# Final combine of the routed expert outputs: gather order, buffers laid over the weight slots, expert ordering within a token, and sharing of the last addition

A Trainium2 kernel in raw Bass, reviewed for correctness before it was run.

## The reference

~~~python
import numpy as np
import jax
import jax.numpy as jnp
def _softmax(x, axis=-1):
    return jax.nn.softmax(x, axis=axis)
def _gelu(x):
    return jax.nn.gelu(x, approximate=True)
def _silu(x):
    return jax.nn.silu(x)
def _sigmoid(x):
    return jax.nn.sigmoid(x)
def _layernorm(x, axis=-1, eps=1e-05):
    m = jnp.mean(x, axis=axis, keepdims=True)
    v = jnp.var(x, axis=axis, keepdims=True)
    return (x - m) / jnp.sqrt(v + eps)
def _scatter_add(tgt, idx, src, axis=0):
    return tgt.at[idx].add(src)
def _segment_sum(src, seg, n):
    return jax.ops.segment_sum(src, seg, n)
kernel_name = 'mk_adaln_d1_jaxref_r4_555c22'
def setup_inputs(seed: int=0):
    np.random.seed(seed)
    _w = jnp.asarray
    def _L0_attn_setup():
        import jax, jax.numpy as jnp
        import numpy as np
        N_HEADS = 16
        D_HEAD = 128
        D_MODEL = 512
        MAXLEN = 512
        key = jax.random.key(seed)
        ks = jax.random.split(key, 9)
        b, t = (2, 512)
        hd = N_HEADS * D_HEAD
        init = 0.02
        return {'x': jax.random.normal(ks[0], (b, t, D_MODEL), dtype=jnp.float32), 'Wq': jax.random.normal(ks[1], (D_MODEL, hd), dtype=jnp.float32) * init, 'bq': jnp.zeros((hd,), dtype=jnp.float32), 'Wk': jax.random.normal(ks[2], (D_MODEL, hd), dtype=jnp.float32) * init, 'bk': jnp.zeros((hd,), dtype=jnp.float32), 'Wv': jax.random.normal(ks[3], (D_MODEL, hd), dtype=jnp.float32) * init, 'bv': jnp.zeros((hd,), dtype=jnp.float32), 'Wo': jax.random.normal(ks[4], (hd, D_MODEL), dtype=jnp.float32) * init, 'bo': jnp.zeros((D_MODEL,), dtype=jnp.float32)}
    _L0_attn_in = _L0_attn_setup()
    def _L0_ffn_setup():
        import jax, jax.numpy as jnp
        import numpy as np
        B, S, H = (2, 256, 512)
        E, K, F = (8, 2, 352)
        N_SHARED = 2
        FS = F * N_SHARED
        ROUTED_SCALE = 1.0
        def _swiglu_mlp(x, wg, wu, wd):
            return jax.nn.silu(x @ wg.T) * (x @ wu.T) @ wd.T
        key = jax.random.key(seed)
        ks = jax.random.split(key, 8)
        def w(k, shape, fan_in):
            return jax.random.normal(k, shape, jnp.float32) * (1.0 / np.sqrt(fan_in))
        return {'hidden_states': jax.random.normal(ks[0], (B, S, H), jnp.float32), 'gate_weight': w(ks[1], (E, H), H), 'w_gate': w(ks[2], (E, F, H), H), 'w_up': w(ks[3], (E, F, H), H), 'w_down': w(ks[4], (E, H, F), F), 'sw_gate': w(ks[5], (FS, H), H), 'sw_up': w(ks[6], (FS, H), H), 'sw_down': w(ks[7], (H, FS), FS)}
    _L0_ffn_in = _L0_ffn_setup()
    _L0_c = _w((lambda *s: np.random.randn(*s).astype(np.float32) * 0.05)(4, 512))
    _L0_wmod = _w((lambda *s: np.random.randn(*s).astype(np.float32) * 0.05)(512, 6 * 512) * 512 ** (-0.5))
    _d = {'L0_attn_x': _L0_attn_in['x'], 'L0_attn_Wq': _L0_attn_in['Wq'], 'L0_attn_bq': _L0_attn_in['bq'], 'L0_attn_Wk': _L0_attn_in['Wk'], 'L0_attn_bk': _L0_attn_in['bk'], 'L0_attn_Wv': _L0_attn_in['Wv'], 'L0_attn_bv': _L0_attn_in['bv'], 'L0_attn_Wo': _L0_attn_in['Wo'], 'L0_attn_bo': _L0_attn_in['bo'], 'L0_ffn_gate_weight': _L0_ffn_in['gate_weight'], 'L0_ffn_w_gate': _L0_ffn_in['w_gate'], 'L0_ffn_w_up': _L0_ffn_in['w_up'], 'L0_ffn_w_down': _L0_ffn_in['w_down'], 'L0_ffn_sw_gate': _L0_ffn_in['sw_gate'], 'L0_ffn_sw_up': _L0_ffn_in['sw_up'], 'L0_ffn_sw_down': _L0_ffn_in['sw_down'], 'L0_c': _L0_c, 'L0_wmod': _L0_wmod}
    _x0 = _d['L0_attn_x']
    _d['L0_attn_x'] = jax.random.normal(jax.random.fold_in(jax.random.key(seed), 1), (4, 512, 512), dtype=_x0.dtype)
    del _x0
    return _d
def reference(L0_attn_x, L0_attn_Wq, L0_attn_bq, L0_attn_Wk, L0_attn_bk, L0_attn_Wv, L0_attn_bv, L0_attn_Wo, L0_attn_bo, L0_ffn_gate_weight, L0_ffn_w_gate, L0_ffn_w_up, L0_ffn_w_down, L0_ffn_sw_gate, L0_ffn_sw_up, L0_ffn_sw_down, L0_c, L0_wmod):
    def _L0_attn_ref(x, Wq, bq, Wk, bk, Wv, bv, Wo, bo):
        import jax, jax.numpy as jnp
        import numpy as np
        N_HEADS = 16
        D_HEAD = 128
        D_MODEL = 512
        MAXLEN = 512
        b, t, _ = x.shape
        h, dh = (N_HEADS, D_HEAD)
        scale = 1.0 / np.sqrt(dh).astype(np.float32)
        q = (x @ Wq + bq).reshape(b, h, t, dh)
        k = (x @ Wk + bk).reshape(b, t, h, dh).transpose(0, 2, 3, 1)
        v = (x @ Wv + bv).reshape(b, t, h, dh).transpose(0, 2, 1, 3)
        logits = jnp.einsum('bhtd,bhds->bhts', q, k) * scale
        mask = jnp.triu(jnp.full((t, t), -jnp.inf, dtype=x.dtype), k=1)
        weights = jax.nn.softmax(logits + mask, axis=-1)
        out = jnp.einsum('bhts,bhsd->bhtd', weights, v)
        out = out.transpose(0, 2, 1, 3).reshape(b, t, h * dh)
        return out @ Wo + bo
    def _L0_ffn_ref(hidden_states, gate_weight, w_gate, w_up, w_down, sw_gate, sw_up, sw_down):
        import jax, jax.numpy as jnp
        import numpy as np
        B, S, H = (2, 256, 512)
        E, K, F = (8, 2, 352)
        N_SHARED = 2
        FS = F * N_SHARED
        ROUTED_SCALE = 1.0
        def _swiglu_mlp(x, wg, wu, wd):
            return jax.nn.silu(x @ wg.T) * (x @ wu.T) @ wd.T
        b, s, h = hidden_states.shape
        x = hidden_states.reshape(-1, h)
        T = x.shape[0]
        logits = x.astype(jnp.float32) @ gate_weight.astype(jnp.float32).T
        scores = jax.nn.softmax(logits, axis=-1)
        topk_w, topk_idx = jax.lax.top_k(scores, K)
        topk_w = topk_w / (jnp.sum(topk_w, axis=-1, keepdims=True) + 1e-20)
        topk_w = topk_w * ROUTED_SCALE
        cw = jnp.zeros((T, E), jnp.float32).at[jnp.arange(T)[:, None], topk_idx].add(topk_w)
        g = jax.nn.silu(jnp.einsum('th,efh->tef', x, w_gate)) * jnp.einsum('th,efh->tef', x, w_up)
        expert_out = jnp.einsum('tef,ehf->teh', g, w_down)
        y = jnp.einsum('te,teh->th', cw, expert_out).reshape(b, s, h)
        y = y + _swiglu_mlp(x, sw_gate, sw_up, sw_down).reshape(b, s, h)
        return y
    x = L0_attn_x
    mod = (_silu(L0_c) @ L0_wmod).reshape(L0_c.shape[0], 6, 1, -1)
    sa, ca, ga, sb, cb, gb = (mod[:, 0], mod[:, 1], mod[:, 2], mod[:, 3], mod[:, 4], mod[:, 5])
    ga = (2 * (ga >= 0) - 1) * jnp.maximum(jnp.abs(ga), 0.25)
    gb = (2 * (gb >= 0) - 1) * jnp.maximum(jnp.abs(gb), 0.25)
    h = _layernorm(x, axis=-1) * (1 + ca) + sa
    x = x + ga * _L0_attn_ref(h, L0_attn_Wq, L0_attn_bq, L0_attn_Wk, L0_attn_bk, L0_attn_Wv, L0_attn_bv, L0_attn_Wo, L0_attn_bo)
    h = _layernorm(x, axis=-1) * (1 + cb) + sb
    x = x + gb * _L0_ffn_ref(h, L0_ffn_gate_weight, L0_ffn_w_gate, L0_ffn_w_up, L0_ffn_w_down, L0_ffn_sw_gate, L0_ffn_sw_up, L0_ffn_sw_down)
    return x
_drawn_inputs = setup_inputs
def setup_inputs(seed=0):
    import zlib
    import numpy as np
    out = dict(_drawn_inputs(seed))
    spreads = {'L0_attn_bq': (0.0, 0.8),
     'L0_attn_bk': (0.0, 0.8),
     'L0_attn_bv': (0.0, 0.309),
     'L0_attn_bo': (0.0, 0.29)}
    factors = {'L0_attn_Wq': 8.0, 'L0_attn_Wk': 8.0, 'L0_attn_Wv': 4.167}
    for name, (base, spread) in spreads.items():
        noise = np.random.default_rng([zlib.crc32(name.encode()), seed]).standard_normal(out[name].shape)
        drawn = base * np.exp(spread * noise) if base else spread * noise
        out[name] = jnp.asarray(drawn.astype(out[name].dtype))
    for name, factor in factors.items():
        out[name] = (out[name] * factor).astype(out[name].dtype)
    return out
~~~

## The kernel before

This version passed the check below.

Parts that the change does not touch are left out, as marked.

~~~python
from contextlib import ExitStack
import numpy as np
import concourse.bass as bass
from concourse import mybir
F32 = mybir.dt.float32
F32R = mybir.dt.float32r
I32 = mybir.dt.int32
U32 = mybir.dt.uint32
ALU = mybir.AluOpType
ACT = mybir.ActivationFunctionType
AX_X = mybir.AxisListType.X
P = 128
D = 512
DC = D // P
B = 4
T = 512
TT = T // P
NT = B * TT
N = B * T
H = 16
HP = H // 2
HD = H * P
NIT = HP * B
TRI = TT * (TT + 1) // 2 * P
E = 8
F = 352
FC = 3
FK = [P, P, F - 2 * P]
NX = E + 2
WG, WU, WD = 0, DC * F, 2 * DC * F
WE = 2 * DC * F + FC * D
NCH = 4 * NIT
CH = NX * WE // NCH
NSLOT = 2 * NT + E
NJ = 2 * NT + NSLOT
SCATTER_AT = NT + 6
SCALE = float(1.0 / np.sqrt(np.float32(P)))
MASKED = -(2.0 ** 100)
EPS = 1e-5
assert CH * NCH == NX * WE and NSLOT % HP == 0 and F == sum(FK)
ROW_AT = [r * (r + 1) // 2 * P for r in range(TT)]
PT_GROUPS = [[(0, 0)], [(1, 0), (3, (TT - 1) * P)], [(2, 0)]]
PT_AT = [0, T, 2 * T]
S_PARTS = [(0, 1), (2,), (3,)]
PT_LEN = [T, T, 2 * P]
COEFS = [("iota", NT * E), ("keep", E * NT), ("edges", E * NT), ("one_e", E), ("tiles", NSLOT * E),
         ("parity", E), ("even", E), ("odd", E), ("next", E), ("load_0", E), ("load_1", E)]
COEF_AT = {name: sum(w for _, w in COEFS[:i]) for i, (name, _) in enumerate(COEFS)}
COEF_W = sum(w for _, w in COEFS)
def coefficients():
    e, t, j = np.arange(E), np.arange(NT), np.arange(NSLOT)
    rows = {
        "iota": np.tile(e - E, NT),
        "keep": np.tile(t > 0, E),
        "edges": np.tile(P * t, E),
# ... lines 56 to 66 left out
def adaln_layer(nc, x, wq, bq, wk, bk, wv, bv, wo, bo, gate_t, wexp, c_t, wmod, ident_in, causal_in,
                tri_in, coef_in, out):
    ctx = ExitStack()
    with ctx:
        def sem(name):
            return ctx.enter_context(nc.semaphore(name))
        def sbuf(scope, name, shape, dt=F32):
            return scope.enter_context(nc.sbuf_tensor(name, shape, dt))
        def dram(name, shape, dt=F32):
            return nc.dram_tensor(name, shape, dt, kind="Internal").ap()
# ... lines 77 to 82 left out
        bank = [ctx.enter_context(nc.psum_tensor(f"bank{i}", [P, T], F32)) for i in range(8)]
# ... lines 84 to 167 left out
        lg = sbuf(s3, "lg", [P, NT, E])
        sc = sbuf(s3, "sc", [P, NT, E])
        ra = sbuf(s3, "ra", [P, NT, E])
        rb = sbuf(s3, "rb", [P, NT, E])
        oh1 = sbuf(s3, "oh1", [P, NT, E])
        oh2 = sbuf(s3, "oh2", [P, NT, E])
        hot = sbuf(s3, "hot", [P, NT, E])
        slot_base = sbuf(s3, "slot_base", [P, NT, E])
        cnt_et = sbuf(s3, "cnt_et", [P, E, NT])
        cum_et = sbuf(s3, "cum_et", [P, E, NT])
        over = sbuf(s3, "over", [P, E, NT])
        r1 = sbuf(s3, "r1", [P, 8, NT])
        e1 = sbuf(s3, "e1", [P, 4, E])
        top_w = sbuf(s3, "top_w", [P, 2, NT])
        pos_i = sbuf(s3, "pos_i", [P, 2, NT], U32)
        pos_r = sbuf(s3, "pos_r", [P, 2, NT], U32)
        j_le = sbuf(s3, "j_le", [P, NSLOT, E])
        j_eq = sbuf(s3, "j_eq", [P, NSLOT, E])
        j_t = sbuf(s3, "j_t", [P, NSLOT, E])
        j_f = sbuf(s3, "j_f", [P, 6, NSLOT])
        tab = sbuf(s3, "tab", [P, 6, NSLOT], I32)
        s34 = ExitStack()
        w_hi = sbuf(s34, "w_hi", [P, 2 * WE], F32R)
        w_lo = sbuf(s34, "w_lo", [P, 2 * WE], F32R)
        s34.close()
        rows_0 = sbuf(s3, "rows_0", [P, NT, D])
        rows_1 = sbuf(s3, "rows_1", [P, NT, D])
        s3.close()
        def cf(name, width, *dims):
            a = coef[:, COEF_AT[name]:COEF_AT[name] + width]
            return a.rearrange(*dims[0:1], **dims[1]) if dims else a
        const_ld = sem("const_ld")
        c_ld = sem("c_ld")
        stage_ld = [sem(f"stage_ld{s}") for s in range(3)]
        x_ld = sem("x_ld")
        silu_c = sem("silu_c")
        mod_full = sem("mod_full")
        mod_ev = sem("mod_ev")
        mod_st = [sem("mod_st0"), sem("mod_st1")]
        modt_full = sem("modt_full")
        modc_ok = sem("modc_ok")
        wq_hi_ok = sem("wq_hi_ok")
        wq_ok = sem("wq_ok")
        dchain = sem("dve_chain")
        mh_ok = sem("minus_half_ok")
# ... lines 213 to 286 left out
        ht_full = sem("ht_full")
        ht_hi_ok = sem("ht_hi_ok")
        ht_ok = sem("ht_ok")
        y_full = sem("y_full")
        y_gb = sem("y_gb")
        y_add = sem("y_add")
        y_ev = sem("y_ev")
        y_st = [sem("y_st0"), sem("y_st1")]
        lg_full = sem("lg_full")
        lg_ok = sem("lg_ok")
        rt_sub = sem("rt_sub")
        rt_exp = sem("rt_exp")
        rt_hot = sem("rt_hot")
        rt_cnt = sem("rt_cnt")
        pos_ok = sem("pos_ok")
        tab_ok = sem("tab_ok")
        sc_ld = [sem("sc_ld0"), sem("sc_ld1")]
        sc_st = [sem("sc_st0"), sem("sc_st1")]
        g_ld = [sem(f"g_ld{t}") for t in range(NT)]
        f_w1 = sem("f_w1")
        f_w2 = sem("f_w2")
        f_gb = sem("f_gb")
        f_ok = sem("f_ok")
        out_st = sem("out_st")
        block = ctx.enter_context(nc.Block())
        def wait_apart(eng, *waits):
            waits = [(s, v if isinstance(v, int) else eng.to_reg(v)) for s, v in waits]
            eng.wait_ge(c_ld, 16)
            for s, v in waits:
                eng.wait_ge(s, v)
        def walk_steps(eng, step):
            step(0, 0, True, False)
            with eng.Fori(0, HP - 1) as p:
                for b in range(1, B):
                    step(p, b, False, False)
                step(p + 1, 0, False, False)
            for b in range(1, B):
                step(HP - 1, b, False, b == B - 1)
        x_t = x.rearrange("(t p) d -> p t d", p=P)
        wq_v = wq.rearrange("(c p) n -> p c n", p=P)
        wk_v = wk.rearrange("(c p) n -> p c n", p=P)
# ... lines 328 to 344 left out
        def _(sp):
# ... lines 346 to 410 left out
            def load_shared(k, at, end):
                sp.dma_start(w_hi[:, at:end].bitcast(F32), wx_hi_d[:, E * WE + at:E * WE + end]).then_inc(we_ld[k], 16)
                sp.dma_start(w_lo[:, at:end].bitcast(F32), wx_lo_d[:, E * WE + at:E * WE + end]).then_inc(we_ld[k], 16)
            def step(p, b, first, last):
                n = p * B + b
# ... lines 416 to 424 left out
                if b == 2:
                    sp.dma_start(slots[:, bass.ds(p * (NSLOT // HP), NSLOT // HP), :],
                                 zero[:, :].unsqueeze(1).to_broadcast([P, NSLOT // HP, D])).then_inc(zero_st, 16)
                if b == 1 and not (isinstance(p, int) and p == HP - 1):
                    nxt = (p + 1) * 2 * P
# ... lines 430 to 456 left out
            def load_w(e, s):
                sp.dma_start(w_hi[:, s * WE:(s + 1) * WE].bitcast(F32), wx_hi_d[:, e * WE:(e + 1) * WE]).then_inc(w_ld[s], 16)
                sp.dma_start(w_lo[:, s * WE:(s + 1) * WE].bitcast(F32), wx_lo_d[:, e * WE:(e + 1) * WE]).then_inc(w_ld[s], 16)
            load_shared(1, WU, WD)
            load_shared(2, WD, WE)
# ... lines 462 to 469 left out
            for b, dst, k in ((0, xr, 0), (1, h2, 1), (2, xr, 0)):
# ... lines 471 to 474 left out
                sp.dma_start(dst[:, :, :], rows_t[:, b * TT:(b + 1) * TT, :]).then_inc(sc_ld[k], 16)
            sp.wait_ge(tab_ok, 1)
            def routed(j, first, last):
                for k in range(2):
                    r = j * 2 + k
                    n = r + 2 * NT
                    nxt = sp.value_load(tab[0:1, 3, bass.ds(r, 1)], min_val=1, max_val=E)
                    load = [sp.value_load(tab[0:1, 4 + s, bass.ds(r, 1)], min_val=0, max_val=1) for s in range(2)]
                    wait_apart(sp, (y_full, n))
                    for s in range(2):
                        with sp.If(load[s]):
                            sp.dma_start(w_hi[:, s * WE:(s + 1) * WE].bitcast(F32), wx_hi_d[:, bass.ds(nxt * WE, WE)])\
                              .then_inc(w_ld[s], 16)
                            sp.dma_start(w_lo[:, s * WE:(s + 1) * WE].bitcast(F32), wx_lo_d[:, bass.ds(nxt * WE, WE)])\
                              .then_inc(w_ld[s], 16)
                    if not (first and k == 0):
                        store_y(r - 1, (k + 1) % 2)
            def store_y(r, s):
                sp.wait_ge(y_ev, r + 1)
                sp.dma_start(y_t[:, bass.ds(r, 1), :], y_sb[:, s, :].unsqueeze(1)).then_inc(y_st[s], 16)
            routed(0, True, False)
            with sp.Fori(1, NSLOT // 2 - 1) as j:
                routed(j, False, False)
            routed(NSLOT // 2 - 1, False, True)
            store_y(NSLOT - 1, 1)
            for t in range(NT):
                sp.wait_ge(f_ok, t + 1)
                sp.dma_start(out_t[:, t, :], rows_1[:, t, :]).then_inc(out_st, 16)
            sp.wait_ge(out_st, 16 * NT)
            for s in range(2):
                sp.wait_ge(y_st[s], 16 * NSLOT // 2)
            sp.wait_ge(zero_st, 16 * HP)
        @block.gpsimd
        def _(pool):
            pool.memset(zero[:, :], 0.0).then_inc(zero_ok, 1)
            pool.memset(mh[:, :], -0.5).then_inc(mh_ok, 1)
            pool.wait_ge(mh_ok, 1)
            def seed(b):
                pool.wait_ge(ln_var, b + 1)
                pool.tensor_tensor(rs0[:, :], ve[:, :], mh[:, :], ALU.pow).then_inc(ln_seed, 1)
            seed(0)
            with pool.Fori(0, B - 1) as b:
                seed(b + 1)
            q_nat_hi = q_hi[:, :, :].rearrange("p h (r j) -> p h r j", j=H)
            q_nat_lo = q_lo[:, :, :].rearrange("p h (r j) -> p h r j", j=H)
            q_in = q_raw[:, :, :].rearrange("p j (h r) -> p h r j", h=2)
            def run(what, base):
                for k, (raw, hi, lo, waits, done) in enumerate(what):
                    wait_apart(pool, *waits)
                    pool.tensor_copy(hi, raw).then_inc(split_hi, 1)
                    pool.wait_ge(split_hi, base + (k + 1))
                    pool.tensor_tensor(lo, raw, hi.bitcast(F32), ALU.subtract).then_inc(done, 1)
            SPB = [7, 6, 7, 7]
            SPP = sum(SPB)
# ... lines 529 to 550 left out
            def step(p, b, first, last):
# ... lines 552 to 561 left out
                if b == 0:
                    waits = [(wo_ld, p * 16 + 16)]
                    if not first:
                        waits.append((wo_full, n * TT))
                    run([(wo_raw[:, :, :], wo_hi[:, :, :], wo_lo[:, :, :], waits, wo_ok)], base + k)
                    k += 1
                for q in range(4):
                    c, s = n * 4 + q, q % 2
                    waits = [(ch_ld[s], n * 32 + (q // 2 + 1) * 16)]
                    if not (first and q < 2):
                        waits.append((ch_st[s], n * 64 + (q // 2) * 32))
                    run([(ch_raw[:, s, :], ch_hi[:, s, :], ch_lo[:, s, :], waits, ch_ok)], base + k)
                    k += 1
# ... lines 575 to 609 left out
            def scatter(b, i):
# ... lines 611 to 613 left out
                for c in range(2):
                    pool.indirect_dma_start(
                        out=rows_d,
                        out_offset=bass.IndirectOffsetOnAxis(ap=pos_r[:, c, b * TT + i:b * TT + i + 1], axis=0),
                        in_=src[:, i, :], in_offset=None,
                        bounds_check=N + NSLOT * P - 1, oob_is_err=True).then_inc(sc_st[b % 2], 16)
            for n in range(NT, SCATTER_AT):
                add_y((n - 1) % NT, n - 1, (n - 1) % 2)
            order = [(b, i) for b in (B - 1, 0, 1, 2) for i in range(TT)]
            pool.wait_ge(pos_ok, 2)
            pool.wait_ge(zero_st, 16 * HP)
            pool.wait_ge(h2_st, 16 * B)
            for n in range(SCATTER_AT, 2 * NT):
                add_y(n - 1 - NT, n - 1, (n - 1) % 2)
                for b, i in order[(n - SCATTER_AT) * 3:(n - SCATTER_AT) * 3 + 3]:
                    scatter(b, i)
            pool.wait_ge(tab_ok, 1)
            def weights_ready(r):
                loads = [pool.value_load(tab[0:1, 1 + s, bass.ds(r, 1)], min_val=32, max_val=32 * E)
                         for s in range(2)]
                own = [] if isinstance(r, int) else [(w_ready, r)]
                wait_apart(pool, (w_ld[0], loads[0]), (w_ld[1], loads[1]), *own)
                pool.memset(sign[:, :], 1.0).then_inc(w_ready, 1)
            weights_ready(0)
            add_y(NT - 1, 2 * NT - 1, 1)
            with pool.Fori(1, NSLOT) as r:
                weights_ready(r)
            pool.wait_ge(y_full, NJ)
            for s in range(2):
                pool.wait_ge(y_st[s], 16 * NSLOT // 2)
            for t in range(NT):
                for c, rows in enumerate((rows_0, rows_1)):
                    pool.indirect_dma_start(
                        out=rows[:, t, :], out_offset=None, in_=y_d,
                        in_offset=bass.IndirectOffsetOnAxis(ap=pos_i[:, c, t:t + 1], axis=0),
                        bounds_check=NSLOT * P - 1, oob_is_err=True).then_inc(g_ld[t], 16)
        @block.scalar
        def _(act):
            act.wait_ge(c_ld, 16)
            act.activation(c_silu[:, :, :], c_in[:, :, :], ACT.Silu).then_inc(silu_c, 1)
            for g in range(4):
                i = load_at["wq", g]
                act.wait_ge(stage_ld[i % 3], 16 * (i // 3 + 1))
                act.activation(wq_hi[:, :, g * D:(g + 1) * D], stage[i % 3], ACT.Copy).then_inc(wq_hi_ok, 1)
                if g == 0:
                    for i in range(TT):
                        act.wait_ge(hf_ok, i + 1)
                        act.activation(h_hi[:, 0:DC, i * P:(i + 1) * P], h_full[:, i % 2], ACT.Copy)\
                           .then_inc(hhi_ok, 1)
            act.wait_ge(const_ld, 5 * 16)
            def q_rows(b, more, first):
                for j in range(H):
                    act.wait_ge(q_full, b * H + (j + 1))
                    if not (first and j < 4):
# ... lines 668 to 670 left out
                    if more and j >= 11 and j < 15:
                        i = j - 11
                        wait_apart(act, (hf_ok, b * TT + (TT + i + 1)))
                        act.activation(h_hi[:, bass.ds((b + 1) * DC, DC), i * P:(i + 1) * P], h_full[:, i % 2],
                                       ACT.Copy).then_inc(hhi_ok, 1)
            q_rows(0, True, True)
            with act.Fori(1, B - 1) as b:
# ... lines 678 to 686 left out
            def step(p, b, first, last):
# ... lines 688 to 700 left out
                def v_part(g):
# ... lines 702 to 704 left out
                    act.activation(v_hi[:, 2 * g:2 * g + 2, :], bank[g][:, :].rearrange("p (i n) -> p i n", i=2),
                                   ACT.Copy).then_inc(v_hi_ok, 1)
                def pt_part(h, g):
                    if g == 0 and not (first and h == 0):
                        act.wait_ge(o_full, n * 2 + h)
                    act.wait_ge(pt_full, n * 6 + (3 * h + g + 1))
                    act.activation(pt_hi[:, PT_AT[g]:PT_AT[g] + PT_LEN[g]], bank[4 + g % 2][:, 0:PT_LEN[g]],
                                   ACT.Copy).then_inc(pt_hi_ok, 1)
                def o_part(h):
                    free = [(wo_full, n * TT)] if h == 0 and not first else []
# ... lines 715 to 718 left out
                if first:
                    v_part(0)
                    act.wait_ge(bo_ld, 16)
                    act.activation(acc[:, 0:NT // 2, :], bo_b[:, :].unsqueeze(1).to_broadcast([P, NT // 2, D]),
                                   ACT.Copy).then_inc(acc_ok, 1)
                    v_part(1)
                for i in range(5):
# ... lines 726 to 742 left out
                if first:
                    act.activation(acc[:, NT // 2:, :], bo_b[:, :].unsqueeze(1).to_broadcast([P, NT // 2, D]),
                                   ACT.Copy).then_inc(acc_ok, 1)
            walk_steps(act, step)
            def xt_part(n, s):
# ... lines 748 to 750 left out
            def load_xin(m, s, tile):
                act.dma_start(xin[:, s, :].unsqueeze(1), rows_t[:, bass.ds(tile, 1), :]).then_inc(xin_ld[s], 16)
            def load_hidden(m, s, batch=None):
                if batch is not None:
                    wait_apart(act, (h2_st, batch * 16 + 16))
                load_xin(m, s, m)
            def job(n, s, prev, nxt, load="again", batch=None):
                act.wait_ge(gt_full, n + 1)
                act.activation(gate_s[:, s, :], bank[0][:, 0:F], ACT.Silu).then_inc(silu_ok, 1)
# ... lines 760 to 776 left out
            def y_part(m, s):
                act.wait_ge(y_full, m + 1)
                if not (isinstance(m, int) and m < 2 * NT + 2):
                    act.wait_ge(y_st[s], (m - (2 * NT + s)) * 8)
                act.activation(y_sb[:, s, :], bank[4 + s][:, :], ACT.Copy).then_inc(y_ev, 1)
            load_hidden(0, 0, 0)
            load_hidden(1, 1)
# ... lines 784 to 796 left out
            act.wait_ge(rt_sub, 1)
            act.activation(sc[:, :, :], ra[:, :, :], ACT.Exp).then_inc(rt_exp, 1)
            job(NT + 1, 1, "shared", True)
            with act.Fori(NT // 2 + 1, NT - 2) as j:
                for k in range(2):
                    job(j * 2 + k, k, "shared", True)
            job(2 * NT - 4, 0, "shared", True)
            for s in range(2):
                act.wait_ge(sc_st[s], 16 * NT)
            for n in range(2 * NT - 3, 2 * NT):
                job(n, n % 2, "shared", True)
            job(2 * NT, 0, "shared", True)
            act.wait_ge(y_add, 2 * NT)
            job(2 * NT + 1, 1, "routed", True)
            with act.Fori(NT + 1, NJ // 2 - 2) as j:
                for k in range(2):
                    job(j * 2 + k, k, "routed", True)
            job(NJ - 4, 0, "routed", True)
            job(NJ - 3, 1, "routed", True, None)
            job(NJ - 2, 0, "routed", True, None)
            job(NJ - 1, 1, "routed", False, None)
            ht_part(NJ - 1)
            y_part(NJ - 1, 1)
            for t in range(NT):
                act.wait_ge(g_ld[t], 32)
                act.activation(rows_0[:, t, :], rows_0[:, t, :], ACT.Copy, scale=top_w[:, 0, t:t + 1])\
                   .then_inc(f_w1, 1)
        @block.tensor
        def _(pe):
            def mm3(dst, terms):
                k, last = 0, 3 * len(terms) - 1
                for sh, sl, mh_, ml in terms:
                    for a, m in ((sh, mh_), (sh, ml), (sl, mh_)):
                        ins = pe.matmul(dst, a, m, start=(k == 0), stop=(k == last))
                        k += 1
                return ins
            pe.wait_ge(silu_c, 1)
            def mod_piece(m):
                i = load_at["mod", m]
                pe.wait_ge(stage_ld[i % 3], 16 * (i // 3 + 1))
                if m >= 1:
                    pe.wait_ge(mod_ev, m)
                for c in range(DC):
                    ins = pe.matmul(bank[6][0:B, :], c_silu[:, c, :], stage[i % 3][:, c, :],
# ... lines 841 to 910 left out
            def step(p, b, first, last):
# ... lines 912 to 940 left out
                def turn(h, groups):
                    if groups[0] == 0:
                        pe.wait_ge(p_ok, n * 6 + (3 * h + 3))
                    for g in groups:
                        blocks = PT_GROUPS[g]
                        if not (first and h == 0 and g < 2):
                            pe.wait_ge(pt_ok, n * 6 + (3 * h + (1 if g == 2 else 0)))
                        for k, at in blocks:
                            for r in range(k, TT):
# ... lines 950 to 953 left out
                def weigh(h):
                    if not first:
                        pe.wait_ge(o_ok, n * 2 + (h - 1))
                    for g, blocks in enumerate(PT_GROUPS):
                        pe.wait_ge(pt_ok, n * 6 + (3 * h + g + 1))
                        pe.wait_ge(v_ok, n * 2 + (1 if g == 0 else 2))
                        for k, at in blocks:
                            w = (TT - k) * P
# ... lines 962 to 1047 left out
            def down(m, s, wofs, free):
# ... lines 1049 to 1051 left out
                mm3(bank[4 + s][:, :],
                    [(ht_hi[0:FK[f], f, :], ht_lo[0:FK[f], f, :], w_hi[0:FK[f], wcol(wofs, WD + f * D, D)],
                      w_lo[0:FK[f], wcol(wofs, WD + f * D, D)]) for f in range(FC)]).then_inc(y_full, 1)
            def job(n, s, wofs, prev_ofs, route=False, prev=True, nxt=True, free=None, up_ld=None):
                half(n, s, wofs, 0)
                if up_ld:
# ... lines 1058 to 1083 left out
            job(NT + 2, 0, WE, WE, free=(y_gb, NT))
            pe.wait_ge(rt_hot, 1)
            pe.wait_ge(ones_ok, 1)
            hot_cols = hot[:, :, :].rearrange("p t e -> p (t e)")
# ... lines 1088 to 1091 left out
            with pe.Fori(NT // 2 + 2, NT) as j:
                for k in range(2):
                    job(j * 2 + k, k, WE, WE, free=(y_gb, j * 2 + (k - 2)))
            pe.wait_ge(tab_ok, 1)
            def read(row, r, most):
                return pe.value_load(tab[0:1, row, bass.ds(r, 1)], min_val=0, max_val=most)
            def routed(j, first, last):
# ... lines 1099 to 1124 left out
        def _(dve):
# ... lines 1126 to 1130 left out
            def mod_piece(m):
# ... lines 1132 to 1136 left out
                if m in (1, 4):
                    dve.tensor_scalar(dst, src, 1.0, None, ALU.add).then_inc(mod_ev, 1)
                elif m in (0, 3):
                    dve.tensor_copy(dst, src).then_inc(mod_ev, 1)
# ... lines 1141 to 1147 left out
            def norm_stats(b, base):
# ... lines 1149 to 1159 left out
                chain(ins)
                dve.tensor_scalar(ve[:, :], mv[:, :, 1], EPS, None, ALU.add).then_inc(ln_var, 1)
                dve.wait_ge(ln_seed, b + 1)
                chain(dve.tensor_tensor(nt1[:, :], rs0[:, :], rs0[:, :], ALU.mult))
# ... lines 1164 to 1166 left out
                for i in range(TT):
                    dve.tensor_scalar(x_in[:, i, :], x_in[:, i, :], mv[:, i, 0:1], rstd[:, i:i + 1],
                                      ALU.subtract, ALU.mult).then_inc(xn_ok, 1)
            LN_CHAIN = 6
            def modulate(b, i, first):
# ... lines 1172 to 1184 left out
            def wq_low(g):
                i = load_at["wq", g]
                dve.wait_ge(wq_hi_ok, g + 1)
                dve.tensor_tensor(wq_lo[:, :, g * D:(g + 1) * D], stage[i % 3],
                                  wq_hi[:, :, g * D:(g + 1) * D].bitcast(F32), ALU.subtract).then_inc(wq_ok, 1)
            norm_stats(0, 0)
            mod_piece(0)
# ... lines 1192 to 1217 left out
            def low(dst, src, hi, bias, done):
                if bias is None:
                    dve.tensor_tensor(dst, src, hi.bitcast(F32), ALU.subtract).then_inc(done, 1)
                else:
                    dve.scalar_tensor_tensor(out=dst, in0=src, scalar=bias, in1=hi.bitcast(F32),
                                             op0=ALU.add, op1=ALU.subtract).then_inc(done, 1)
            def k_part(p, n, h):
                dve.wait_ge(k_hi_ok, n * 2 + (h + 1))
# ... lines 1226 to 1326 left out
            def add_out(m, b, i):
                dve.wait_ge(wo_full, m * TT + (i + 1))
                t = b * TT + i
                dve.tensor_tensor(acc[:, t, :], acc[:, t, :], bank[i % 2][:, :], ALU.add).then_inc(wo_add, 1)
            def c_stats(b, t):
                dve.wait_ge(x1_ok, b + 1)
                dve.bn_stats(stat[:, t, :], acc[:, b * TT + t, :]).then_inc(c_stat, 1)
            def c_moments(b):
                dve.wait_ge(c_stat, b * TT + TT)
# ... lines 1336 to 1338 left out
                dve.wait_ge(c_chain, b * C_CHAIN + 1)
                dve.tensor_scalar(ve[:, :], mv[:, :, 1], EPS, None, ALU.add).then_inc(c_var, 1)
            def c_rstd(b):
                dve.wait_ge(c_seed, b + 1)
# ... lines 1343 to 1352 left out
            def c_rows(b, t):
                dve.scalar_tensor_tensor(out=h2[:, t, :], in0=acc[:, b * TT + t, :], scalar=mv[:, t, 0:1],
                                         in1=mods[:, b, 2, :], op0=ALU.subtract, op1=ALU.mult).then_inc(c_xn, 1)
                dve.wait_ge(c_xn, b * TT + (t + 1))
                dve.scalar_tensor_tensor(out=h2[:, t, :], in0=h2[:, t, :], scalar=rstd[:, t:t + 1],
                                         in1=mods[:, b, 1, :], op0=ALU.mult, op1=ALU.add).then_inc(h2_ok, 1)
            C_CHAIN = 5
# ... lines 1360 to 1379 left out
            def y_part(m, s, b):
# ... lines 1381 to 1383 left out
                dve.tensor_tensor(y_sb[:, s, :].unsqueeze(1), bank[4 + s][:, :].unsqueeze(1),
                                  gb_row(b), ALU.mult).then_inc(y_gb, 1)
            def job(n, s, prev, nxt, b_prev=None, route=False, between=None):
                if prev:
                    ht_part(n - 1)
# ... lines 1389 to 1433 left out
            def highest(scores_, top):
                link(dve.tensor_reduce(top, scores_, AX_X, ALU.max))
                link(dve.tensor_tensor(ra[:, :, :], scores_, bt(top), ALU.is_equal))
                link(dve.tensor_tensor(ra[:, :, :], ra[:, :, :], iota_e, ALU.mult))
            def lowest_of(hot_):
                link(dve.tensor_reduce(r1[:, 1, :], ra[:, :, :], AX_X, ALU.min))
                link(dve.tensor_tensor(hot_, iota_e, bt(r1[:, 1, :]), ALU.is_equal))
            def less_max():
                dve.wait_ge(lg_ok, NT)
                link(dve.tensor_reduce(r1[:, 0, :], lg[:, :, :], AX_X, ALU.max))
                dve.tensor_tensor(ra[:, :, :], lg[:, :, :], bt(r1[:, 0, :]), ALU.subtract).then_inc(rt_sub, 1)
            def softmax():
                dve.wait_ge(rt_exp, 1)
                link(dve.tensor_reduce(r1[:, 0, :], sc[:, :, :], AX_X, ALU.add))
                link(dve.reciprocal(r1[:, 2, :], r1[:, 0, :]))
                link(dve.tensor_tensor(sc[:, :, :], sc[:, :, :], bt(r1[:, 2, :]), ALU.mult))
            def first_expert():
                highest(sc[:, :, :], r1[:, 3, :])
                lowest_of(oh1[:, :, :])
            def others():
                link(dve.scalar_tensor_tensor(out=rb[:, :, :], in0=oh1[:, :, :], scalar=-4.0,
                                              in1=sc[:, :, :], op0=ALU.mult, op1=ALU.add))
                link(dve.tensor_reduce(r1[:, 4, :], rb[:, :, :], AX_X, ALU.max))
            def second_expert():
                link(dve.tensor_tensor(ra[:, :, :], rb[:, :, :], bt(r1[:, 4, :]), ALU.is_equal))
                link(dve.tensor_tensor(ra[:, :, :], ra[:, :, :], iota_e, ALU.mult))
                lowest_of(oh2[:, :, :])
                dve.tensor_tensor(hot[:, :, :], oh1[:, :, :], oh2[:, :, :], ALU.add).then_inc(rt_hot, 1)
            def weights():
                link(dve.tensor_tensor(r1[:, 5, :], r1[:, 3, :], r1[:, 4, :], ALU.add))
                link(dve.tensor_scalar(r1[:, 5, :], r1[:, 5, :], 1e-20, None, ALU.add))
                link(dve.reciprocal(r1[:, 6, :], r1[:, 5, :]))
                for c in range(2):
                    link(dve.tensor_tensor(top_w[:, c, :], r1[:, 3 + c, :], r1[:, 6, :], ALU.mult))
            before = bank[7][:, 0:NT * E].rearrange("p (t e) -> p t e", e=E)
            count = bank[7][:, NT * E:2 * NT * E].rearrange("p (t e) -> p e t", e=E)
            def totals():
                dve.wait_ge(rt_cnt, 1)
                link(dve.tensor_copy(cnt_et[:, :, :], count))
                flat = "p e t -> p (e t)"
                link(dve.tensor_tensor_scan(cum_et[:, :, :].rearrange(flat), cf("keep", NT * E),
                                            cnt_et[:, :, :].rearrange(flat), 0.0, ALU.mult, ALU.add))
            def tiles_of():
                total = cum_et[:, :, NT - 1:NT]
                link(dve.tensor_tensor(over[:, :, :], total.to_broadcast([P, E, NT]),
                                       cf("edges", NT * E, "p (e t) -> p e t", dict(t=NT)), ALU.is_gt))
                link(dve.tensor_reduce(e1[:, 0, :], over[:, :, :], AX_X, ALU.add))
                link(dve.tensor_scalar(e1[:, 1, :], e1[:, 0, :], 1.0, None, ALU.max))
            def first_tiles():
                link(dve.tensor_tensor_scan(e1[:, 2, :], cf("one_e", E), e1[:, 1, :], 0.0, ALU.mult, ALU.add))
                link(dve.tensor_tensor(e1[:, 3, :], e1[:, 2, :], e1[:, 1, :], ALU.subtract))
                link(dve.tensor_tensor(cum_et[:, :, :], cum_et[:, :, :], cnt_et[:, :, :], ALU.subtract))
# ... lines 1486 to 1491 left out
            def position(c):
                link(dve.tensor_tensor(ra[:, :, :], slot_base[:, :, :], (oh1, oh2)[c][:, :, :], ALU.mult))
                link(dve.tensor_reduce(r1[:, 7, :], ra[:, :, :], AX_X, ALU.add))
                link(dve.tensor_copy(pos_i[:, c, :], r1[:, 7, :]))
                dve.tensor_scalar(pos_r[:, c, :], r1[:, 7, :], float(N), None, ALU.add).then_inc(pos_ok, 1)
                dve.wait_ge(pos_ok, c + 1)
            def begun():
                tiles = cf("tiles", NSLOT * E, "p (j e) -> p j e", dict(e=E))
                first_ = e1[:, 3, :].unsqueeze(1).to_broadcast([P, NSLOT, E])
                link(dve.tensor_tensor(j_le[:, :, :], first_, tiles, ALU.is_le))
                link(dve.tensor_tensor(j_eq[:, :, :], first_, tiles, ALU.is_equal))
            def table(row):
                src, name = ((j_le, "parity"), (j_le, "even"), (j_le, "odd"),
                             (j_le, "next"), (j_eq, "load_0"), (j_eq, "load_1"))[row]
                weight = cf(name, E).unsqueeze(1).to_broadcast([P, NSLOT, E])
                link(dve.tensor_tensor(j_t[:, :, :], src[:, :, :], weight, ALU.mult))
                link(dve.tensor_reduce(j_f[:, row, :], j_t[:, :, :], AX_X, ALU.add))
            def tables_done():
                dve.tensor_copy(tab[:, :, :], j_f[:, :, :]).then_inc(tab_ok, 1)
            job(NT, 0, "shared", True, b_prev=B - 1, between=less_max)
            softmax()
            job(NT + 1, 1, "shared", True, b_prev=0, between=first_expert)
            others()
            second_expert()
            job(NT + 2, 0, "shared", True, b_prev=0)
            weights()
            job(NT + 3, 1, "shared", True, b_prev=0, between=totals)
            tiles_of()
            first_tiles()
            job(NT + 4, 0, "shared", True, b_prev=0, between=slots_of)
            position(0)
            job(NT + 5, 1, "shared", True, b_prev=1, between=lambda: position(1))
            begun()
            for k in range(6):
                job(NT + 6 + k, k % 2, "shared", True, b_prev=(5 + k) // TT)
                table(k)
            tables_done()
            for n in range(2 * NT - 4, 2 * NT):
                job(n, n % 2, "shared", True, b_prev=(n - 1 - NT) // TT)
            job(2 * NT, 0, "shared", True, b_prev=B - 1)
            job(2 * NT + 1, 1, "routed", True)
            with dve.Fori(NT + 1, NJ // 2 - 1) as j:
                for k in range(2):
                    job(j * 2 + k, k, "routed", True)
            job(NJ - 2, 0, "routed", True)
            job(NJ - 1, 1, "routed", False)
            ht_part(NJ - 1)
            for t in range(NT):
                a = rows_1[:, t, :]
                dve.wait_ge(f_w1, t + 1)
                dve.scalar_tensor_tensor(out=a, in0=a, scalar=top_w[:, 1, t:t + 1],
                                         in1=rows_0[:, t, :], op0=ALU.mult, op1=ALU.add).then_inc(f_w2, 1)
                dve.wait_ge(f_w2, t + 1)
                dve.tensor_tensor(a, a, mods[:, t // TT, 3, :], ALU.mult).then_inc(f_gb, 1)
                dve.wait_ge(f_gb, t + 1)
                dve.tensor_tensor(a, a, acc[:, t, :], ALU.add).then_inc(f_ok, 1)
def _experts(w_gate, w_up, w_down, sw_gate, sw_up, sw_down):
    out = np.zeros((P, NX, WE), w_gate.dtype)
    for e in range(NX):
        if e < E:
            g, u, d = w_gate[e], w_up[e], w_down[e]
        else:
            part = slice((e - E) * F, (e - E + 1) * F)
            g, u, d = sw_gate[part], sw_up[part], sw_down[:, part]
        for at, w in ((WG, g), (WU, u)):
            out[:, e, at:at + DC * F] = w.T.reshape(DC, P, F).transpose(1, 0, 2).reshape(P, DC * F)
        rows = np.zeros((FC * P, D), d.dtype)
        rows[:F] = d.T
        out[:, e, WD:] = rows.reshape(FC, P, D).transpose(1, 0, 2).reshape(P, FC * D)
    return out.reshape(P, NX * WE)
def kernel(**inputs):
    import concourse.bacc as _bacc
    from concourse.bass_utils import run_bass_kernel_spmd as _run
    a = {k.replace("L0_", ""): np.asarray(v) for k, v in inputs.items()}
# ... lines 1566 to 1582 left out
    args = {k: nc.dram_tensor(k, v.shape, mybir.dt.from_np(v.dtype), kind="ExternalInput").ap()
            for k, v in arrays.items()}
    out = nc.dram_tensor("out", (N, D), F32, kind="ExternalOutput").ap()
# ... lines 1586 to 1589 left out
~~~

## The change

The change overlaps half of the final gather with the last expert's tiles. Each token's two experts are put in index order, so the first of them is never expert 7. Its rows can then be gathered as soon as every tile before expert 7 is stored, into buffers laid over the weight slot that expert 7 does not use. A new row of `tab` carries the two store counts to wait for, and Pool takes over the last six residual additions from the Vector engine.

~~~diff
--- before.py
+++ after.py
@@ -32,8 +32,9 @@
 NCH = 4 * NIT
 CH = NX * WE // NCH
 NSLOT = 2 * NT + E
 NJ = 2 * NT + NSLOT
+POOL_SUMS = NT - 6
 SCATTER_AT = NT + 6
 SCALE = float(1.0 / np.sqrt(np.float32(P)))
 MASKED = -(2.0 ** 100)
 EPS = 1e-5
@@ -184,15 +185,20 @@
         j_le = sbuf(s3, "j_le", [P, NSLOT, E])
         j_eq = sbuf(s3, "j_eq", [P, NSLOT, E])
         j_t = sbuf(s3, "j_t", [P, NSLOT, E])
         j_f = sbuf(s3, "j_f", [P, 6, NSLOT])
-        tab = sbuf(s3, "tab", [P, 6, NSLOT], I32)
+        tab = sbuf(s3, "tab", [P, 7, NSLOT], I32)
         s34 = ExitStack()
         w_hi = sbuf(s34, "w_hi", [P, 2 * WE], F32R)
         w_lo = sbuf(s34, "w_lo", [P, 2 * WE], F32R)
         s34.close()
-        rows_0 = sbuf(s3, "rows_0", [P, NT, D])
-        rows_1 = sbuf(s3, "rows_1", [P, NT, D])
+        rows = []
+        for part in range(2):
+            for c in range(2):
+                rows.append(sbuf(s3, f"rows_{c}_{part}", [P, WE]))
+        def row(c, t):
+            a = rows[(t // (NT // 2)) * 2 + c]
+            return a[:, t % (NT // 2) * D:(t % (NT // 2) + 1) * D]
         s3.close()
         def cf(name, width, *dims):
             a = coef[:, COEF_AT[name]:COEF_AT[name] + width]
             return a.rearrange(*dims[0:1], **dims[1]) if dims else a
@@ -301,13 +307,14 @@
         pos_ok = sem("pos_ok")
         tab_ok = sem("tab_ok")
         sc_ld = [sem("sc_ld0"), sem("sc_ld1")]
         sc_st = [sem("sc_st0"), sem("sc_st1")]
+        g0_ld = sem("g0_ld")
         g_ld = [sem(f"g_ld{t}") for t in range(NT)]
         f_w1 = sem("f_w1")
         f_w2 = sem("f_w2")
         f_gb = sem("f_gb")
-        f_ok = sem("f_ok")
+        f_ok = [sem("f_ok_vector"), sem("f_ok_pool")]
         out_st = sem("out_st")
         block = ctx.enter_context(nc.Block())
         def wait_apart(eng, *waits):
             waits = [(s, v if isinstance(v, int) else eng.to_reg(v)) for s, v in waits]
@@ -497,10 +504,13 @@
                 routed(j, False, False)
             routed(NSLOT // 2 - 1, False, True)
             store_y(NSLOT - 1, 1)
             for t in range(NT):
-                sp.wait_ge(f_ok, t + 1)
-                sp.dma_start(out_t[:, t, :], rows_1[:, t, :]).then_inc(out_st, 16)
+                if t < POOL_SUMS:
+                    sp.wait_ge(f_ok[0], t + 1)
+                else:
+                    sp.wait_ge(f_ok[1], t + 1 - POOL_SUMS)
+                sp.dma_start(out_t[:, t, :], row(1, t)).then_inc(out_st, 16)
             sp.wait_ge(out_st, 16 * NT)
             for s in range(2):
                 sp.wait_ge(y_st[s], 16 * NSLOT // 2)
             sp.wait_ge(zero_st, 16 * HP)
@@ -637,17 +647,25 @@
             weights_ready(0)
             add_y(NT - 1, 2 * NT - 1, 1)
             with pool.Fori(1, NSLOT) as r:
                 weights_ready(r)
+            def gather(c, t):
+                pool.indirect_dma_start(
+                    out=row(c, t), out_offset=None, in_=y_d,
+                    in_offset=bass.IndirectOffsetOnAxis(ap=pos_i[:, c, t:t + 1], axis=0),
+                    bounds_check=NSLOT * P - 1, oob_is_err=True).then_inc(g_ld[t] if c else g0_ld, 16)
+            stored = [pool.value_load(tab[0:1, 6, s:s + 1], min_val=8, max_val=8 * NSLOT) for s in range(2)]
+            wait_apart(pool, (y_st[0], stored[0]), (y_st[1], stored[1]))
+            for t in range(NT):
+                gather(0, t)
             pool.wait_ge(y_full, NJ)
             for s in range(2):
                 pool.wait_ge(y_st[s], 16 * NSLOT // 2)
             for t in range(NT):
-                for c, rows in enumerate((rows_0, rows_1)):
-                    pool.indirect_dma_start(
-                        out=rows[:, t, :], out_offset=None, in_=y_d,
-                        in_offset=bass.IndirectOffsetOnAxis(ap=pos_i[:, c, t:t + 1], axis=0),
-                        bounds_check=NSLOT * P - 1, oob_is_err=True).then_inc(g_ld[t], 16)
+                gather(1, t)
+            for t in range(POOL_SUMS, NT):
+                pool.wait_ge(f_gb, t + 1)
+                pool.tensor_tensor(row(1, t), row(1, t), acc[:, t, :], ALU.add).then_inc(f_ok[1], 1)
         @block.scalar
         def _(act):
             act.wait_ge(c_ld, 16)
             act.activation(c_silu[:, :, :], c_in[:, :, :], ACT.Silu).then_inc(silu_c, 1)
@@ -817,10 +835,11 @@
             job(NJ - 1, 1, "routed", False, None)
             ht_part(NJ - 1)
             y_part(NJ - 1, 1)
             for t in range(NT):
-                act.wait_ge(g_ld[t], 32)
-                act.activation(rows_0[:, t, :], rows_0[:, t, :], ACT.Copy, scale=top_w[:, 0, t:t + 1])\
+                if t == 0:
+                    act.wait_ge(g0_ld, 16 * NT)
+                act.activation(row(0, t), row(0, t), ACT.Copy, scale=top_w[:, 0, t:t + 1])\
                    .then_inc(f_w1, 1)
         @block.tensor
         def _(pe):
             def mm3(dst, terms):
@@ -1458,8 +1477,16 @@
                 link(dve.tensor_tensor(ra[:, :, :], rb[:, :, :], bt(r1[:, 4, :]), ALU.is_equal))
                 link(dve.tensor_tensor(ra[:, :, :], ra[:, :, :], iota_e, ALU.mult))
                 lowest_of(oh2[:, :, :])
                 dve.tensor_tensor(hot[:, :, :], oh1[:, :, :], oh2[:, :, :], ALU.add).then_inc(rt_hot, 1)
+                dve.wait_ge(rt_hot, 1)
+            def in_order():
+                link(dve.tensor_tensor(ra[:, :, :], hot[:, :, :], iota_e, ALU.mult))
+                lowest_of(oh1[:, :, :])
+                link(dve.tensor_tensor(oh2[:, :, :], hot[:, :, :], oh1[:, :, :], ALU.subtract))
+                for c, hot_ in enumerate((oh1, oh2)):
+                    link(dve.tensor_tensor(ra[:, :, :], sc[:, :, :], hot_[:, :, :], ALU.mult))
+                    link(dve.tensor_reduce(r1[:, 3 + c, :], ra[:, :, :], AX_X, ALU.add))
             def weights():
                 link(dve.tensor_tensor(r1[:, 5, :], r1[:, 3, :], r1[:, 4, :], ALU.add))
                 link(dve.tensor_scalar(r1[:, 5, :], r1[:, 5, :], 1e-20, None, ALU.add))
                 link(dve.reciprocal(r1[:, 6, :], r1[:, 5, :]))
@@ -1506,15 +1533,18 @@
                 weight = cf(name, E).unsqueeze(1).to_broadcast([P, NSLOT, E])
                 link(dve.tensor_tensor(j_t[:, :, :], src[:, :, :], weight, ALU.mult))
                 link(dve.tensor_reduce(j_f[:, row, :], j_t[:, :, :], AX_X, ALU.add))
             def tables_done():
-                dve.tensor_copy(tab[:, :, :], j_f[:, :, :]).then_inc(tab_ok, 1)
+                link(dve.tensor_copy(tab[:, 0:6, :], j_f[:, :, :]))
+                link(dve.tensor_scalar(j_f[:, 0, 0:1], e1[:, 3, E - 1:E], 8.0, 8.0, ALU.mult, ALU.add))
+                link(dve.tensor_scalar(j_f[:, 0, 1:2], e1[:, 3, E - 1:E], 8.0, None, ALU.mult))
+                dve.tensor_copy(tab[:, 6, 0:2], j_f[:, 0, 0:2]).then_inc(tab_ok, 1)
             job(NT, 0, "shared", True, b_prev=B - 1, between=less_max)
             softmax()
             job(NT + 1, 1, "shared", True, b_prev=0, between=first_expert)
             others()
             second_expert()
-            job(NT + 2, 0, "shared", True, b_prev=0)
+            job(NT + 2, 0, "shared", True, b_prev=0, between=in_order)
             weights()
             job(NT + 3, 1, "shared", True, b_prev=0, between=totals)
             tiles_of()
             first_tiles()
@@ -1536,16 +1566,18 @@
             job(NJ - 2, 0, "routed", True)
             job(NJ - 1, 1, "routed", False)
             ht_part(NJ - 1)
             for t in range(NT):
-                a = rows_1[:, t, :]
+                a = row(1, t)
                 dve.wait_ge(f_w1, t + 1)
+                dve.wait_ge(g_ld[t], 16)
                 dve.scalar_tensor_tensor(out=a, in0=a, scalar=top_w[:, 1, t:t + 1],
-                                         in1=rows_0[:, t, :], op0=ALU.mult, op1=ALU.add).then_inc(f_w2, 1)
+                                         in1=row(0, t), op0=ALU.mult, op1=ALU.add).then_inc(f_w2, 1)
                 dve.wait_ge(f_w2, t + 1)
                 dve.tensor_tensor(a, a, mods[:, t // TT, 3, :], ALU.mult).then_inc(f_gb, 1)
-                dve.wait_ge(f_gb, t + 1)
-                dve.tensor_tensor(a, a, acc[:, t, :], ALU.add).then_inc(f_ok, 1)
+                if t < POOL_SUMS:
+                    dve.wait_ge(f_gb, t + 1)
+                    dve.tensor_tensor(a, a, acc[:, t, :], ALU.add).then_inc(f_ok[0], 1)
 def _experts(w_gate, w_up, w_down, sw_gate, sw_up, sw_down):
     out = np.zeros((P, NX, WE), w_gate.dtype)
     for e in range(NX):
         if e < E:
~~~

## The check

The check is the build for the chip, then a run in the instruction-level simulator with its race detector on. The run must end, and the outputs must be finite and agree with the reference within bounds. The ways it can end:

A. it passes
B. a data race: two accesses to the same memory (SBUF, PSUM or DRAM) that nothing orders, a PSUM bank conflict among them
C. a semaphore race: a wait that different increments can meet, or an increment or clear that is not ordered with a wait and can change what the wait sees
D. deadlock or hang: instructions wait on each other for ever, whether the build finds the cycle, the simulator stops, or the run times out
E. NaN or inf turns up in an output or on the way
F. wrong values: finite, but they differ from the reference by more than the check allows
G. a read of memory that was never written or still holds another tile's data, or an access out of bounds
H. the build refuses the kernel: no space, an operand or instruction that the hardware rules do not allow, or a check of the builder such as low-precision accumulation
I. the chip stops the program with an error

## The review, before the run

Constants: NT=16, NSLOT=40, NJ=72, WE=4352, POOL_SUMS=10. Let f be the first tile of expert 7, `e1[:, 3, E-1]`. Every expert has at least one tile and the total is at most 39, so f lies in 7..38.

**Early gather against the y stores.** `in_order` takes the minimum of `hot * iota_e`, where iota is e-8, so `oh1` is the lower expert and `oh2 = hot - oh1` the higher. Expert 7 can therefore never be c=0, and every `pos_i[:, 0, :]` row lies in tiles below f.
- The waits are 8f+8 on `y_st[0]` and 8f on `y_st[1]`.
- f=32: 264 and 256. The 16 even and 16 odd stores below f are complete, and the even wait also needs part of store 32.
- f=33: 272 and 264. The 17 even and 16 odd stores are complete, plus part of store 33.
- One wait always falls inside a 16-count. The Trainium skill (DMA: Bandwidth & Descriptors) says an intermediate value does not tell which bytes have landed. Here the partial store belongs to expert 7, which gather 0 never reads.
- Stores on one `y_st[s]` are serialised by `act.wait_ge(y_st[s], (m - (2 * NT + s)) * 8)`, so the count cannot be filled out of order.
- Store f or f+1 always exists, so neither wait can hang.
- Stores to later tiles run beside the gather on disjoint DRAM rows. The old scatter into `rows_d` already ran beside reads of `rows_t`, so exact addresses seem to be what the detector compares.

**Buffers over weights.** Four `[P, WE]` tensors replace `w_hi` and `w_lo` (2·WE each) exactly. In order they are hi slot 0 (c=0), hi slot 1 (c=1), lo slot 0 (c=0), lo slot 1 (c=1).
- Expert 0 sits in slot 0, because the second shared pass uses offset WE. Expert 7 therefore sits in slot 1.
- Gather 0 overwrites slot 0, last read by PE for tile f-1. The store of f-1 is fully counted (`y_st[0]` if f is odd, `y_st[1]` if even) and follows `y_ev`, `y_full` and that tile's down matmul.
- A load of "expert 8" into slot 0 would collide. The old gather waited on no such load and passed, so the unseen load flags very likely exclude it.
- Gather 1 still waits `y_full` NJ and all 320 counts on each `y_st`.
- Eight rows of 512 are 4096, within 4352.

**Table.** `tab` grows to seven rows. The copy of rows 0:6 is linked before `j_f[:, 0, 0:2]` is reused, and `tab_ok` follows the last copy. Values are exact small integers within 8..320. Only the two written words of row 6 are read.

**Routing.** `dve.wait_ge(rt_hot, 1)` orders `hot` before `in_order`. PE reads only `hot`, so rewriting `oh1` and `oh2` is free. `r1` rows 3 and 4 are recomputed from `sc` before `weights()`, so weights and positions are permuted together.

**Tail counts.**
- `g0_ld` takes 16 gathers and is awaited at 256. Each `g_ld[t]` takes one gather and is awaited at 16.
- Act scales `row(0, t)`, and DVE waits for both `f_w1` and `g_ld[t]`.
- DVE raises `f_ok[0]` to 10 and Pool raises `f_ok[1]` to 6. SP waits for 1..10, then 1..6.
- Pool's sums wait `f_gb` t+1. Its read of `acc` follows its own `add_y` through `y_add`, Act's wait for 2·NT, and `y_full` NJ.
- No engine needs Pool between `weights_ready` and the tail, so the new waits close no cycle.

**Least trust.** The early gather deserves it: the half-count waits, plus an indirect read of `y_d` beside live stores, which a conservative detector could flag. The second doubt is the 160-byte shift of `w_hi` and `w_lo` caused by the larger `tab`. Shared weights are loaded near the end of attention, and the older buffers under them are not shown. No line indicates a boundary that tight.

Chances: A 74%, B 10%, C 6%, D 2%, E 1%, F 3%, G 1%, H 3%, I 0%.

Forecast: A

## The result

The version failed with a semaphore race.

~~~text
SemaphoreRace: Pool (I-1967) waits for semaphore $210 y_st0 >= 264, which can be met part-way through SP (I-961) (incremented it to 240), SP (I-961) (incremented it to 256), SP (I-961) (incremented it to 272): on hardware the wait may pass before all of it has landed.
~~~

## The repair

A later version passed the same check. Against the failing version:

~~~diff
--- before.py
+++ after.py
@@ -647,19 +647,19 @@
             weights_ready(0)
             add_y(NT - 1, 2 * NT - 1, 1)
             with pool.Fori(1, NSLOT) as r:
                 weights_ready(r)
             def gather(c, t):
                 pool.indirect_dma_start(
                     out=row(c, t), out_offset=None, in_=y_d,
                     in_offset=bass.IndirectOffsetOnAxis(ap=pos_i[:, c, t:t + 1], axis=0),
                     bounds_check=NSLOT * P - 1, oob_is_err=True).then_inc(g_ld[t] if c else g0_ld, 16)
-            stored = [pool.value_load(tab[0:1, 6, s:s + 1], min_val=8, max_val=8 * NSLOT) for s in range(2)]
+            stored = [pool.value_load(tab[0:1, 6, s:s + 1], min_val=16, max_val=8 * NSLOT) for s in range(2)]
             wait_apart(pool, (y_st[0], stored[0]), (y_st[1], stored[1]))
             for t in range(NT):
                 gather(0, t)
             pool.wait_ge(y_full, NJ)
             for s in range(2):
                 pool.wait_ge(y_st[s], 16 * NSLOT // 2)
             for t in range(NT):
                 gather(1, t)
             for t in range(POOL_SUMS, NT):
@@ -1529,21 +1529,22 @@
                 link(dve.tensor_tensor(j_eq[:, :, :], first_, tiles, ALU.is_equal))
             def table(row):
                 src, name = ((j_le, "parity"), (j_le, "even"), (j_le, "odd"),
                              (j_le, "next"), (j_eq, "load_0"), (j_eq, "load_1"))[row]
                 weight = cf(name, E).unsqueeze(1).to_broadcast([P, NSLOT, E])
                 link(dve.tensor_tensor(j_t[:, :, :], src[:, :, :], weight, ALU.mult))
                 link(dve.tensor_reduce(j_f[:, row, :], j_t[:, :, :], AX_X, ALU.add))
             def tables_done():
                 link(dve.tensor_copy(tab[:, 0:6, :], j_f[:, :, :]))
-                link(dve.tensor_scalar(j_f[:, 0, 0:1], e1[:, 3, E - 1:E], 8.0, 8.0, ALU.mult, ALU.add))
-                link(dve.tensor_scalar(j_f[:, 0, 1:2], e1[:, 3, E - 1:E], 8.0, None, ALU.mult))
-                dve.tensor_copy(tab[:, 6, 0:2], j_f[:, 0, 0:2]).then_inc(tab_ok, 1)
+                for s in range(2):
+                    link(dve.tensor_reduce(e1[:, 0, s:s + 1], j_le[:, s:NSLOT:2, E - 1], AX_X, ALU.add))
+                link(dve.tensor_scalar(e1[:, 1, 0:2], e1[:, 0, 0:2], -16.0, 8.0 * NSLOT, ALU.mult, ALU.add))
+                dve.tensor_copy(tab[:, 6, 0:2], e1[:, 1, 0:2]).then_inc(tab_ok, 1)
             job(NT, 0, "shared", True, b_prev=B - 1, between=less_max)
             softmax()
             job(NT + 1, 1, "shared", True, b_prev=0, between=first_expert)
             others()
             second_expert()
             job(NT + 2, 0, "shared", True, b_prev=0, between=in_order)
             weights()
             job(NT + 3, 1, "shared", True, b_prev=0, between=totals)
             tiles_of()
~~~

## Which parts matter

Each of these was run through the same check:

- only the part of the repair at lines 656 to 656 (from `stored = [pool.value_load(tab[0:1, 6, s:s + 1], min_val=8, max_val=8 *`) of the failing version: failed with a semaphore race, as before
- only the part of the repair at lines 1538 to 1540 (from `link(dve.tensor_scalar(j_f[:, 0, 0:1], e1[:, 3, E - 1:E], 8.0, 8.0, AL`) of the failing version: passed the check

## Why

**The fault.** Two lines of `tables_done` compute the values that Pool later waits for on the store semaphores:

- `link(dve.tensor_scalar(j_f[:, 0, 0:1], e1[:, 3, E - 1:E], 8.0, 8.0, ALU.mult, ALU.add))` gives 8f+8 for `y_st[0]`.
- `link(dve.tensor_scalar(j_f[:, 0, 1:2], e1[:, 3, E - 1:E], 8.0, None, ALU.mult))` gives 8f for `y_st[1]`.

Here f is the first tile of expert 7. Pool loads the two values into `stored` and waits on them with `wait_apart(pool, (y_st[0], stored[0]), (y_st[1], stored[1]))`.

Each store raises its semaphore by 16: `.then_inc(y_st[s], 16)`. A value that means "whole stores" is therefore a multiple of 16. For even f, 8f+8 leaves remainder 8. For odd f, 8f leaves remainder 8. Every routing thus puts exactly one of the two waits half-way through a store.

**The message.** The value 264 is 8f+8 with f = 32.

- The even tiles below 32 are 0, 2, ..., 30. That is 16 stores, or a count of 256.
- In SP's `Fori(1, NSLOT // 2 - 1)`, trip j stores tile 2j in its second half and brings `y_st[0]` to 16(j+1). The counts 240, 256 and 272 are therefore the stores of tiles 28, 30 and 32.
- 264 lies between 256 and 272. It can be met when only part of the store of tile 32 has posted its increments, which is what the tool calls "part-way".
- At this f the other wait is 8·32 = 256, a whole count.

**The repair.** The new lines count, for each parity, the slots at or after f, using `j_le[:, s:NSLOT:2, E - 1]`. They then form `-16.0` times that count plus `8.0 * NSLOT`, which is 16 times the number of stores of that parity below f.

- f = 32: four even and four odd slots remain, so both waits become 320 − 64 = 256.
- f = 33: three even and four odd slots remain, so the waits are 272 and 256.

Both values are always multiples of 16, so, with at most one store in flight on each semaphore, each wait is met by whole stores. The results now go through `e1` rows 0 and 1 instead of `j_f`. That is only a choice of scratch space.

**Which lines count.** The runs decide. The `tables_done` part alone passed. The change of `min_val=8` to `min_val=16` alone failed with a semaphore race as before. It only tightens the declared bound on the loaded value and leaves the value itself unchanged.

**Cure or silence.** The repair states the intended condition exactly, so it removes the ambiguous wait. On the code shown, the old wait was the stronger of the two. Act's `act.wait_ge(y_st[s], (m - (2 * NT + s)) * 8)` comes before each `y_ev` except those of the first two tiles, the first on each semaphore, and SP waits for `y_ev` before it stores. So at most one store is in flight on each `y_st`. A count of 264 on `y_st[0]` therefore already implied that the even tiles 0 to 30 had landed, and gather 0 reads nothing from tile 32.

**Not settled.** The message lists three stores although Act's wait separates them. It does not show whether the detector took account of that ordering or merely listed nearby increments. No run shows an odd f. By the arithmetic the fault then moves to `y_st[1]`.

## On a chip

Probably only the checker objects. The Trainium skill (DMA: Bandwidth & Descriptors) says an intermediate count does not tell which bytes have landed, and that two DMAs in flight on one semaphore can fill a count early. Here Act's wait on `y_st[s]` keeps one store in flight per semaphore, and the half-landed store holds rows of expert 7 that gather 0 does not read. This rests on the code and that page; nothing was run on a chip.

## The review in hindsight

The review found the exact place and even the exact numbers: "f=32: 264 and 256" and "One wait always falls inside a 16-count." It also cited the rule that an intermediate value says nothing about which bytes have landed, and it named these half-count waits as the place that deserved least trust. It then chose A and gave C only 6%.

The step that went wrong was to close the doubt with "Here the partial store belongs to expert 7, which gather 0 never reads" and "the count cannot be filled out of order." Both statements hold on the code shown, but they answer whether the data are safe. The check also judges the wait itself, and letter C covers a wait that different increments can meet. The forecast treated a harmless half-count as likely to be accepted.

The surrounding code pointed the other way. The DMA waits elsewhere whose counts are printed are whole counts: `16 * NSLOT // 2`, `n * 32 + (q // 2 + 1) * 16`, and `(m - (2 * NT + s)) * 8`, whose factor is even and so gives multiples of 16. The new formula was the one that broke this pattern, and it did so for every f. The remaining work on buffers, routing and tail counts cleared those parts, and the repaired version, which leaves them unchanged, passed.

## What to carry to other kernels

When a wait value on a DMA semaphore is computed at run time, take it modulo the increment (16 here) for both parities and at the extremes of the input. Here a value inside an increment was a semaphore race to the checker, even though by the code the bytes needed had already landed. Count whole transfers and multiply by 16, rather than scaling by half an increment an index that can be odd. A whole count is not enough by itself: check also whether a later transfer on the same semaphore can be in flight, because its early increments can fill the count. Ask separately whether the data are safe and whether the wait names one definite set of completed transfers.
